# A change to a kernel

A Trainium2 kernel in Tile for eight cores. Each change is traced through the code before it is run; then its result is given, and at the end why.

## The inputs

From the reference program:

~~~python
kernel_name = 'mk_sandwich_d1_jaxref_r4_185ccd'
_drawn_inputs = setup_float32
def setup_float32(seed: int=0):
    np.random.seed(seed)
    _w = jnp.asarray
    def _L0_attn_setup():
        import jax, jax.numpy as jnp
        import numpy as np
        EMBED = 1024
        HEADS = 16
        HEAD_DIM = EMBED // HEADS
        ROT = 64
        B, S = (1, 512)
        MASK_VAL = -1000000000.0
        def _rotate_every_two(x):
            r = jnp.stack((x[..., 1::2], x[..., ::2]), axis=-1)
            return r.reshape(x.shape)
        def _fixed_pos_embedding(seq_len, rot_dim):
            inv_freq = 1.0 / 10000.0 ** (jnp.arange(0, rot_dim, 2, dtype=jnp.float32) / rot_dim)
            t = jnp.arange(seq_len, dtype=jnp.float32)
            sinusoid = jnp.einsum('i,j->ij', t, inv_freq)
            return (jnp.sin(sinusoid), jnp.cos(sinusoid))
        def _apply_rotary(x, sin, cos):
            sin = jnp.repeat(sin[None, :, None, :], 2, axis=3)
            cos = jnp.repeat(cos[None, :, None, :], 2, axis=3)
            return x * cos + _rotate_every_two(x) * sin
        key = jax.random.key(0)
        ks = jax.random.split(key, 5)
        sc = 0.02
        return {'hidden_states': jax.random.normal(ks[0], (B, S, EMBED), jnp.float32), 'Wq': jax.random.normal(ks[1], (EMBED, EMBED), jnp.float32) * sc, 'Wk': jax.random.normal(ks[2], (EMBED, EMBED), jnp.float32) * sc, 'Wv': jax.random.normal(ks[3], (EMBED, EMBED), jnp.float32) * sc, 'Wo': jax.random.normal(ks[4], (EMBED, EMBED), jnp.float32) * sc}
    _L0_attn_in = _L0_attn_setup()
    def _L0_ffn_setup():
        import jax, jax.numpy as jnp
        import numpy as np
        ALPHA = 32
        R = 16
        SCALING = ALPHA / R
        key = jax.random.key(0)
        k1, k2, k3, k4 = jax.random.split(key, 4)
        B_, S, D = (4, 512, 1024)
        H, r, O = (8, R, 1024)
        x = jax.random.normal(k1, (B_, S, D), dtype=jnp.float32)
        A = jax.random.normal(k2, (H, r, D), dtype=jnp.float32) * 0.02
        Bm = jax.random.normal(k3, (H, O, r), dtype=jnp.float32) * 0.02
        Wr = jax.random.normal(k4, (H, D), dtype=jnp.float32) * 0.02
        br = jnp.zeros((H,), dtype=jnp.float32)
        return {'x': x, 'A': A, 'B': Bm, 'Wr': Wr, 'br': br}
    _L0_ffn_in = _L0_ffn_setup()
    _d = {'L0_attn_hidden_states': _L0_attn_in['hidden_states'], 'L0_attn_Wq': _L0_attn_in['Wq'], 'L0_attn_Wk': _L0_attn_in['Wk'], 'L0_attn_Wv': _L0_attn_in['Wv'], 'L0_attn_Wo': _L0_attn_in['Wo'], 'L0_ffn_A': _L0_ffn_in['A'], 'L0_ffn_B': _L0_ffn_in['B'], 'L0_ffn_Wr': _L0_ffn_in['Wr'], 'L0_ffn_br': _L0_ffn_in['br']}
    _x0 = _d['L0_attn_hidden_states']
    _d['L0_attn_hidden_states'] = jax.random.normal(jax.random.fold_in(jax.random.key(0), 1), (4, 512, 1024), dtype=_x0.dtype)
    del _x0
    return _d
def setup_float32(seed=0):
    import zlib
    import numpy as np
    out = dict(_drawn_inputs(seed))
    spreads = {'L0_ffn_br': (0.0, 0.1)}
    factors = {}
    for name, (base, spread) in spreads.items():
        noise = np.random.default_rng([zlib.crc32(name.encode()), seed]).standard_normal(out[name].shape)
        drawn = base * np.exp(spread * noise) if base else spread * noise
        out[name] = jnp.asarray(drawn.astype(out[name].dtype))
    for name, factor in factors.items():
        out[name] = (out[name] * factor).astype(out[name].dtype)
    return out
def setup_inputs():
    return {k: jnp.asarray(v).astype(jnp.bfloat16) for k, v in setup_float32(0).items()}
~~~

## The kernel

This version passes the check below.

~~~python
import numpy as np
import ml_dtypes
from concourse import bass, mybir
from concourse.libnrt import (
    PhysicalAddress,
    get_dma_mask_from_physical,
    logical_to_physical_core_id,
)
ACT = mybir.ActivationFunctionType
OP = mybir.AluOpType
AX = mybir.AxisListType
ET = mybir.EngineType
BF = mybir.dt.bfloat16
F32 = mybir.dt.float32
EPS = 1e-5
NEG = -1.0e30
def input_shard_spec():
    return {
        "L0_attn_hidden_states": (("core_a", "core_b"), None, None),
        "L0_attn_Wq": (None, "hbm"),
        "L0_attn_Wk": (None, "hbm"),
        "L0_attn_Wv": (None, "hbm"),
    }
def _rope_table():
    inv = (1.0 / 10000.0 ** (np.arange(0, 64, 2, dtype=np.float32) / 64)).astype(np.float32)
    ang = np.arange(512, dtype=np.float32)[:, None] * inv[None, :]
    s, c = np.sin(ang), np.cos(ang)
    tab = np.zeros((128, 512), np.float32)
    for p in range(128):
        i = (p % 64) // 2
        tab[p] = (c[:, i] + s[:, i]) if p % 2 == 0 else (c[:, i] - s[:, i])
    return 0.25 * tab
def _consts():
    eye = np.eye(128, dtype=np.float32)
    basis = np.zeros((128, 128), np.float32)
    for i in range(0, 128, 2):
        basis[i, i] = basis[i, i + 1] = basis[i + 1, i] = 1.0
        basis[i + 1, i + 1] = -1.0
    r = np.arange(64)
    half = np.where(r[None, :] <= r[:, None], 0.0, NEG)
    lhs0, lhs1 = np.zeros((64, 128)), np.zeros((64, 128))
    lhs0[r, r] = 1.0
    lhs1[r[:63], 64 + r[:63]] = 1.0
    lhs1[63, 0:64] = 1.0
    rhs1 = half.copy()
    rhs1[63] = NEG
    low = np.tile(np.concatenate([lhs0, lhs1, half, rhs1], axis=1), (2, 1))
    return np.concatenate([eye, basis, low], axis=1).astype(ml_dtypes.bfloat16)
def _perm():
    eye = np.eye(128, dtype=np.float32)
    return np.concatenate([eye, np.roll(eye, 64, axis=1)], axis=0).astype(ml_dtypes.bfloat16)
def _pair():
    q = np.arange(128)
    return np.where(q[:, None] % 64 == q[None, :] % 64, 0.5, 0.0).astype(np.float32)
def _route(arm, rank):
    ph = logical_to_physical_core_id(arm.logical - arm.logical % 8 + rank, arm.node_id_4)
    return dict(
        pid=PhysicalAddress.from_phys(ph).pnc,
        routing_id=arm.pa.rid,
        dma_engine_mask=get_dma_mask_from_physical(arm.pa.phys, ph),
    )
def _engines(arm, src, dst):
    base = arm.logical - arm.logical % 8
    ps = logical_to_physical_core_id(base + src, arm.node_id_4)
    pd = logical_to_physical_core_id(base + dst, arm.node_id_4)
    return bin(get_dma_mask_from_physical(ps, pd)).count("1")
def kernel(tc, ins, outs):
    nc = tc.nc
    out = outs[0].ap().flatten_outer_dims()
    consts_d = nc.inline_tensor(_consts())
    rope_d = nc.inline_tensor(_rope_table())
    perm_d = nc.inline_tensor(_perm())
    pair_d = nc.inline_tensor(_pair())
    drams = dict(consts=consts_d, rope=rope_d, perm=perm_d, pair=pair_d)
    with (
        tc.sbuf_pool(name="w", bufs=1) as w,
        tc.sbuf_pool(name="wk", bufs=2) as wk,
        tc.sbuf_pool(name="sm", bufs=4) as sm,
        tc.psum_pool(name="ps", bufs=1) as ps,
    ):
        arecv = [w.tile([128, 4, 64], BF, name=f"arecv{t}") for t in range(4)]
        recv = [w.tile([128, 8, 512], BF, name=f"recv{t}") for t in range(4)]
        with tc.collective(
            replica_groups=[list(range(8))],
            shared_outs=[t[:] for t in arecv + recv],
            sems=8,
        ) as cc:
            _Kernel(tc, nc, ins, out, drams, w, wk, sm, ps, arecv, recv, cc).order()
class _Kernel:
    def __init__(self, tc, nc, ins, out, drams, w, wk, sm, ps, arecv, recv, cc):
        self.tc, self.nc, self.ins, self.out, self.d = tc, nc, ins, out, drams
        self.w, self.wk, self.sm, self.ps = w, wk, sm, ps
        self.arecv, self.recv, self.cc = arecv, recv, cc
    def load(self):
        nc, w, ins = self.nc, self.w, self.ins
        x = ins["L0_attn_hidden_states"]
        pid = nc.sync.partition_id()
        h = pid % 2
        self.xt = xt = w.tile([128, 4, 1024], BF, name="xt")
        self.cst = cst = w.tile([128, 5, 128], BF, name="cst")
        self.wv = w.tile([128, 8, 512], BF, name="wv")
        self.wkk = w.tile([128, 8, 512], BF, name="wkk")
        self.wq = w.tile([128, 8, 512], BF, name="wq")
        self.wo = w.tile([128, 8, 1024], BF, name="wo")
        self.rope = w.tile([128, 512], F32, name="rope")
        self.perm = w.tile([128, 128], BF, name="perm")
        self.pair = w.tile([128, 128], F32, name="pair")
        self.xo = w.tile([128, 4, 512], BF, name="xo")
        self.bn = w.tile([128, 8, 128], BF, name="bn")
        self.an = w.tile([128, 1024], BF, name="an")
        self.wrn = w.tile([8, 1024], BF, name="wrn")
        self.brb = w.tile([128, 8], BF, name="brb")
        nc.scalar.preload_act_table_set("natural_log_exp_and_others")
        for t in range(2):
            nc.sync.dma_start(out=xt[:, t, :], in_=x[0, t * 128:(t + 1) * 128, :])
        nc.scalar.dma_start(out=cst[:], in_=self.d["consts"][:, :].rearrange("p (a c) -> p a c", a=5))
        v = ins["L0_attn_Wv"][:, :].rearrange("(k p) c -> p k c", p=128)
        for g in range(2):
            nc.sync.dma_start(out=self.wv[:, g * 4:(g + 1) * 4, :], in_=v[:, g * 4:(g + 1) * 4, :])
        for g in range(2):
            for tile, name in ((self.wkk, "L0_attn_Wk"), (self.wq, "L0_attn_Wq")):
                v = ins[name][:, :].rearrange("(k p) c -> p k c", p=128)
                nc.sync.dma_start(out=tile[:, :, g * 256:(g + 1) * 256], in_=v[:, :, g * 256:(g + 1) * 256])
            if g == 0:
                nc.sync.dma_start(out=self.rope[:], in_=self.d["rope"][:, :])
                for t in range(2, 4):
                    nc.sync.dma_start(out=xt[:, t, :], in_=x[0, t * 128:(t + 1) * 128, :])
        nc.sync.dma_start(out=self.an[:], in_=ins["L0_ffn_A"][:, :, :].rearrange("h r d -> (h r) d"))
        nc.sync.dma_start(out=self.wrn[:], in_=ins["L0_ffn_Wr"][:, :])
        nc.sync.dma_start(out=self.bn[:], in_=ins["L0_ffn_B"][:, :, :].rearrange("h (p i) r -> p h (i r)", p=128))
        nc.sync.dma_start(out=self.brb[:], in_=ins["L0_ffn_br"][:].unsqueeze(0).to_broadcast([128, 8]))
        nc.sync.dma_start(out=self.perm[:], in_=self.d["perm"][bass.ds(h * 128, 128), :])
        wod = ins["L0_attn_Wo"]
        for g in range(2):
            row = h * 512 if g == 0 else 512 - h * 512
            nc.sync.dma_start(
                out=self.wo[:, g * 4:(g + 1) * 4, :],
                in_=wod[bass.ds(row, 512), :].rearrange("(k p) c -> p k c", p=128),
            )
        nc.sync.dma_start(out=self.pair[:], in_=self.d["pair"][:, :])
        for t in range(4):
            for g in range(2):
                nc.sync.dma_start(out=self.xo[g * 64:(g + 1) * 64, t, :],
                                  in_=x[0, bass.ds(h * 64 + t * 128, 64), g * 512:(g + 1) * 512])
        self.ident, self.basis = cst[:, 0, :], cst[:, 1, :]
        self.eps = w.tile([128, 1], F32, name="eps")
        nc.gpsimd.memset(self.eps[:], EPS)
        self.leps = w.tile([128, 1], F32, name="leps")
        nc.gpsimd.memset(self.leps[:], float(np.log(EPS / 256.0)))
        self.vt = w.tile([128, 4, 512], BF, name="vt")
        self.xnT = w.tile([128, 8, 512], BF, name="xnT")
        self.kqT = w.tile([128, 4, 2, 512], BF, name="kqT")
    def bank(self, tag, shape, dt=F32, bufs=1):
        return self.ps.tile(shape, dt, name=tag, bufs=bufs)
    def wide(self, shape):
        self.turn += 1
        return self.bank("kq" if self.turn > 8 else ("kq", "y", "pp")[self.turn % 3], shape)
    def tr(self, shape):
        return self.ps.tile(shape, BF, name="tr")
    def rsqrt(self, v, scale, bias):
        nc = self.nc
        lg = self.sm.tile([128, 1], F32, name="lg")
        nc.scalar.activation(lg[:], v, ACT.Ln, bias=bias, scale=scale)
        rs = self.sm.tile([128, 1], F32, name="rs")
        nc.scalar.activation(rs[:], lg[:], ACT.Exp, scale=-0.5)
        return rs[:], lg[:]
    def ln_stats(self, t):
        nc, sm, xt = self.nc, self.sm, self.xt
        st = sm.tile([128, 2, 6], F32, name="st")
        for g in range(2):
            nc.vector.bn_stats(st[:, g, :], xt[:, t, g * 512:(g + 1) * 512])
        mv = sm.tile([128, 2], F32, name="mv")
        nc.vector.bn_aggr(mv[:], st[:])
        r, _ = self.rsqrt(mv[:, 1:2], 1.0, self.eps[:])
        xn = self.xn[t] = self.wk.tile([128, 1024], BF, name="xn", bufs=4)
        nc.vector.tensor_scalar(xn[:], xt[:, t, :], mv[:, 0:1], r, op0=OP.subtract, op1=OP.mult)
    def ln_flip(self, t):
        nc, xn = self.nc, self.xn[t]
        tr = self.tr([128, 8, 128])
        for c in range(8):
            nc.tensor.transpose(tr[:, c, :], xn[:, c * 128:(c + 1) * 128], self.ident)
        nc.vector.tensor_copy(self.xnT[:, :, t * 128:(t + 1) * 128], tr[:])
    def vproj(self, t):
        nc = self.nc
        p = self.wide([128, 512])
        for c in range(8):
            nc.tensor.matmul(p[:], self.xnT[:, c, t * 128:(t + 1) * 128], self.wv[:, c, :], start=c == 0, stop=c == 7)
        nc.scalar.copy(self.vt[:, t, :], p[:])
    def kq_mm(self, j, u):
        nc = self.nc
        p = self.wide([128, 2, 256])
        for i, wt in enumerate((self.wkk, self.wq)):
            for c in range(8):
                nc.tensor.matmul(p[:, i, :], wt[:, c, j * 128:(j + 1) * 128], self.xnT[:, c, u * 256:(u + 1) * 256],
                                 start=c == 0, stop=c == 7)
        raw = self.wk.tile([128, 2, 256], BF, name="kqraw")
        nc.scalar.copy(raw[:], p[:])
        self.kqp[j, u] = p, raw
    def kq_rot(self, j, u):
        nc = self.nc
        p, raw = self.kqp.pop((j, u))
        nc.tensor.matmul(p[:].rearrange("p a b -> p (a b)"), self.basis, raw[:].rearrange("p a b -> p (a b)"),
                         start=True, stop=True)
        nc.vector.tensor_tensor(self.kqT[:, j, :, u * 256:(u + 1) * 256], p[:],
                                self.rope[:, u * 256:(u + 1) * 256].unsqueeze(1).to_broadcast([128, 2, 256]),
                                op=OP.mult)
    def scores(self, t, j):
        nc, kqT = self.nc, self.kqT
        if j == 0:
            self.ssum[t] = self.w.tile([128, 8], F32, name=f"ssum{t}")
        nk = 128 * (t + 1)
        s = [self.bank("s", [128, 512], bufs=3) for _ in range(2)]
        for e in range(2):
            r = slice(64 * e, 64 * e + 64)
            nc.tensor.matmul(s[e][:, 0:nk], kqT[r, j, 1, t * 128:(t + 1) * 128], kqT[r, j, 0, 0:nk],
                             start=True, stop=False, skip_group_check=True)
        for half in range(2):
            for e in range(2):
                r = slice(64 * e, 64 * e + 64)
                c0 = nk - 128 + 64 * half
                nc.tensor.matmul(s[e][:, c0:c0 + 64], self.cst[r, 2 + half, :],
                                 self.cst[r, 4, half * 64:(half + 1) * 64], start=False, stop=True,
                                 skip_group_check=True)
        p = self.wk.tile([128, 2, 512], BF, name="p", bufs=3)
        for e in range(2):
            nm = self.sm.tile([128, 1], F32, name="nm")
            nc.vector.tensor_reduce(nm[:], s[e][:, 0:nk], axis=AX.X, op=OP.max, negate=True)
            nc.scalar.activation(p[:, e, 0:nk], s[e][:, 0:nk], ACT.Exp, bias=nm[:],
                                 accum_out=self.ssum[t][:, 2 * j + e:2 * j + e + 1])
        self.probs[t, j] = p
    def flip(self, t, j):
        nc = self.nc
        p = self.probs.pop((t, j))
        tr = self.tr([128, 2, 4, 128])
        for e in range(2):
            for k in range(t + 1):
                nc.tensor.transpose(tr[:, e, k, :], p[:, e, k * 128:(k + 1) * 128], self.ident)
        pT = self.wk.tile([128, 2, 4, 128], BF, name="pT", bufs=3)
        if t > 1 and j % 2:
            nc.scalar.copy(pT[:, :, 0:t + 1, :], tr[:, :, 0:t + 1, :])
        else:
            nc.vector.tensor_copy(pT[:, :, 0:t + 1, :], tr[:, :, 0:t + 1, :])
        self.flips[t, j] = pT
    def values(self, t, j):
        nc = self.nc
        if j == 0:
            self.otok[t] = self.w.tile([128, 8, 64], BF, name=f"otok{t}")
        av = self.bank("av", [128, 2, 64])
        pT = self.flips.pop((t, j))
        for e in range(2):
            hd = 2 * j + e
            for k in range(t + 1):
                nc.tensor.matmul(av[:, e, :], pT[:, e, k, :], self.vt[:, k, hd * 64:(hd + 1) * 64],
                                 start=k == 0, stop=k == t, skip_group_check=True)
        rec = self.sm.tile([128, 2, 1], F32, name="rec")
        nc.vector.reciprocal(rec[:, :, 0], self.ssum[t][:, 2 * j:2 * j + 2])
        nc.vector.tensor_tensor(self.otok[t][:, 2 * j:2 * j + 2, :], av[:], rec[:].to_broadcast([128, 2, 64]),
                                op=OP.mult)
    def attn_close(self, t):
        nc, w = self.nc, self.w
        otok = self.otok[t]
        ot = otok[:].rearrange("p h d -> p (h d)")
        p = self.ps.tile([128, 4, 128], F32, name="tr")
        for c in range(4):
            nc.tensor.matmul(p[:, c, :], ot[:, c * 128:(c + 1) * 128], self.perm[:], start=True, stop=True,
                             skip_group_check=True)
        asend = w.tile([128, 4, 64], BF, name=f"asend{t}")
        aown = w.tile([128, 4, 64], BF, name=f"aown{t}")
        nc.vector.tensor_copy(asend[:], p[:, :, 64:128])
        nc.scalar.copy(aown[:], p[:, :, 0:64])
        return asend, aown
    def wo_center(self):
        nc, w = self.nc, self.w
        sums = w.tile([128, 8], F32, name="wosum")
        nm = w.tile([128, 8], F32, name="womean")
        for c in range(8):
            junk = self.wk.tile([128, 1024], BF, name="junk")
            nc.scalar.activation(junk[:], self.wo[:, c, :], ACT.Copy, accum_out=sums[:, c:c + 1])
            nc.vector.tensor_scalar(nm[:, c:c + 1], sums[:, c:c + 1], 1.0 / 1024.0, None, op0=OP.mult)
            nc.vector.tensor_scalar(self.wo[:, c, :], self.wo[:, c, :], nm[:, c:c + 1], None, op0=OP.subtract)
            yield
    def prepare(self):
        nc, w = self.nc, self.w
        self.aw = aw = w.tile([128, 8, 136], BF, name="aw")
        self.bm = bm = w.tile([128, 1024], BF, name="bm")
        mus = []
        for n, src in ((128, self.an), (8, self.wrn)):
            sm_ = w.tile([n, 1], F32, name=f"asum{n}")
            junk = self.wk.tile([128, 1024], BF, name="junk")
            nc.scalar.activation(junk[0:n, :], src[:], ACT.Copy, accum_out=sm_[:])
            mu = w.tile([n, 1], F32, name=f"amu{n}")
            nc.vector.tensor_scalar(mu[:], sm_[:], 1.0 / 1024.0, None, op0=OP.mult)
            nc.vector.tensor_scalar(src[:], src[:], mu[:], None, op0=OP.subtract)
        bp = w.tile([128, 8, 8, 16], BF, name="bp")
        nc.gpsimd.tensor_copy(bp[:], self.bn[:].rearrange("p h (i r) -> p i h r", i=8))
        yield
        for n, src, col in ((128, self.an, 0), (8, self.wrn, 128)):
            tr = self.tr([128, 8, n])
            for c in range(8):
                nc.tensor.transpose(tr[:, c, :], src[:, c * 128:(c + 1) * 128], self.ident[0:n, 0:n])
            nc.vector.tensor_copy(aw[:, :, col:col + n], tr[:])
            yield
        mv = w.tile([128, 4, 2], F32, name="xomv")
        for t in range(4):
            st = self.sm.tile([128, 1, 6], F32, name="sto")
            nc.vector.bn_stats(st[:, 0, :], self.xo[:, t, :])
            nc.vector.bn_aggr(mv[:, t, :], st[:])
        yield
        p = self.bank("pp", [128, 8])
        nc.tensor.matmul(p[:], self.pair[:], mv[:].rearrange("p a b -> p (a b)"), start=True, stop=True)
        self.nmx = w.tile([128, 8], F32, name="nmx")
        nc.vector.tensor_scalar(self.nmx[:], p[:], -1.0, None, op0=OP.mult)
        tr = self.tr([128, 8, 128])
        for i in range(8):
            nc.tensor.transpose(tr[:, i, :], bp[:, i, :, :].rearrange("p h r -> p (h r)"), self.ident)
        bsum = w.tile([128, 1], F32, name="bsum")
        braw = w.tile([128, 8, 128], BF, name="braw")
        nc.scalar.activation(braw[:], tr[:], ACT.Copy, accum_out=bsum[:])
        bmu = w.tile([128, 1], F32, name="bmu")
        nc.vector.tensor_scalar(bmu[:], bsum[:], 1.0 / 1024.0, None, op0=OP.mult)
        nc.vector.tensor_scalar(bm[:].rearrange("q (p i) -> q i p", i=8), braw[:], bmu[:], None, op0=OP.subtract)
        yield
        yield
        tr = self.tr([128, 8, 128])
        for c in range(8):
            nc.tensor.transpose(tr[:, c, :], bm[:, c * 128:(c + 1) * 128], self.ident)
        bT = w.tile([128, 8, 128], BF, name="bT")
        nc.vector.tensor_copy(bT[:], tr[:])
        yield
        g = self.bank("pp", [128, 128])
        for c in range(8):
            nc.tensor.matmul(g[:], bT[:, c, :], bT[:, c, :], start=c == 0, stop=c == 7)
        self.gram = w.tile([128, 2, 128], BF, name="gram")
        nc.vector.tensor_copy(self.gram[:, 0, :], g[:])
        nc.vector.tensor_tensor(self.gram[:, 1, :], g[:], self.gram[:, 0, :], op=OP.subtract)
    def sumsq(self, src, bias, p):
        nc = self.nc
        sq = self.sm.tile([128, 1], F32, name="sq")
        junk = self.wk.tile([128, 512], BF, name="junk2")
        nc.scalar.activation(junk[:], src, ACT.Square, bias=bias, accum_out=sq[:])
        nc.tensor.matmul(p, self.pair[:], sq[:], start=True, stop=True, skip_group_check=True)
        return p
    def post(self, t, aown):
        nc, sm, wk = self.nc, self.sm, self.wk
        yt, pt = (("y", "pp"), ("y", "pp"), ("kq", "s"), ("s", "s"))[t]
        nb = 3 if yt == "s" else 1
        y = self.bank(yt, [128, 512], bufs=nb)[:]
        pp = self.bank(pt, [128, 512], bufs=3 if pt == "s" else 1)[:]
        for c in range(8):
            src = aown if c < 4 else self.arecv[t]
            for g in range(2):
                nc.tensor.matmul(y[g * 64:(g + 1) * 64, :], src[:, c % 4, :], self.wo[:, c, g * 512:(g + 1) * 512],
                                 start=c == 0, stop=c == 7, skip_group_check=True)
        yield
        v1 = self.sumsq(y, 0.0, pp[:, 0:1])
        r1, _ = self.rsqrt(v1, 1.0 / 512.0, self.eps[:])
        yield
        x1 = wk.tile([128, 512], BF, name="x1")
        nc.vector.scalar_tensor_tensor(x1[:], y, r1, self.xo[:, t, :], op0=OP.mult, op1=OP.add)
        tr = self.bank(yt, [128, 4, 128], BF, nb)
        for c in range(4):
            nc.tensor.transpose(tr[:, c, :], x1[:, c * 128:(c + 1) * 128], self.ident)
        x1T = wk.tile([128, 4, 128], BF, name="x1T")
        nc.vector.tensor_copy(x1T[:], tr[:])
        yield
        r2, l2 = self.rsqrt(self.sumsq(x1[:], self.nmx[:, 2 * t:2 * t + 1], pp[:, 1:2]), 1.0 / 512.0, self.eps[:])
        w2 = sm.tile([128, 1], F32, name="w2")
        nc.scalar.activation(w2[:], l2, ACT.Exp, bias=self.leps[:])
        lw = pp[:, 8:144]
        for c in range(8):
            for dup in range(2):
                nc.tensor.matmul(lw[dup * 64:(dup + 1) * 64, :], x1T[:, c % 4, (c // 4) * 64:(c // 4 + 1) * 64],
                                 self.aw[:, c, :], start=c == 0, stop=c == 7, skip_group_check=True)
        z = sm.tile([128, 8], F32, name="z")
        nc.vector.scalar_tensor_tensor(z[:], lw[:, 128:136], r2, self.brb[:], op0=OP.mult, op1=OP.add)
        nz = sm.tile([128, 1], F32, name="nz")
        nc.vector.tensor_reduce(nz[:], z[:], axis=AX.X, op=OP.max, negate=True)
        ez = sm.tile([128, 8, 1], F32, name="ez")
        sz = sm.tile([128, 1], F32, name="sz")
        nc.scalar.activation(ez[:, :, 0], z[:], ACT.Exp, bias=nz[:], accum_out=sz[:])
        lo = wk.tile([128, 8, 16], BF, name="lo")
        nc.vector.tensor_tensor(lo[:], lw[:, 0:128].rearrange("p (h r) -> p h r", h=8),
                                ez[:].to_broadcast([128, 8, 16]), op=OP.mult)
        lof = lo[:].rearrange("p h r -> p (h r)")
        e3 = sm.tile([128, 1], F32, name="e3")
        nc.gpsimd.tensor_scalar(e3[:], sz[:], sz[:], w2[:], op0=OP.mult, op1=OP.mult)
        yield
        trl = self.bank(yt, [128, 128], BF, nb)
        nc.tensor.transpose(trl[:], lof, self.ident)
        loT = wk.tile([128, 128], BF, name="loT")
        nc.vector.tensor_copy(loT[:], trl[:])
        yield
        u = pp[:, 144:272]
        for i in range(2):
            nc.tensor.matmul(u, loT[:], self.gram[:, i, :], start=i == 0, stop=i == 1, skip_group_check=True)
        f = self.bank(yt, [128, 512], bufs=nb)[:]
        for g in range(2):
            nc.tensor.matmul(f[g * 64:(g + 1) * 64, :], loT[:, g * 64:(g + 1) * 64], self.bm[:, g * 512:(g + 1) * 512],
                             start=True, stop=True, skip_group_check=True)
        junk = wk.tile([128, 128], F32, name="junk3")
        q = sm.tile([128, 1], F32, name="q")
        nc.vector.tensor_tensor_reduce(junk[:], u, lof, 1.0, 0.0, OP.mult, OP.add, q[:])
        r3, _ = self.rsqrt(q[:], 1.0 / 1024.0, e3[:])
        nc.vector.scalar_tensor_tensor(self.recv[t][:, 0, :], f, r3, x1[:], op0=OP.mult, op1=OP.add)
    def exchange(self, xt=None, asend=None, gts=()):
        nc, cc = self.nc, self.cc
        outv = self.out.rearrange("(b t h k) c -> t k b h c", b=4, t=4, h=2)
        for arm in self.tc.SwitchCoreId([ET.Pool, ET.SP, ET.Activation] if gts else [ET.Pool]):
            r = arm.logical % 8
            if asend is not None:
                cc.remote_dma(self.arecv[xt][:], asend[:], remote_sem=cc.sems[xt], **_route(arm, r ^ 1))
                cc.wait_inc(cc.sems[xt], _engines(arm, r ^ 1, r), acquire=[self.arecv[xt][:]])
            for gt in gts:
                rv = self.recv[gt]
                if r:
                    cc.remote_dma(rv[:, r, :], rv[:, 0, :], remote_sem=cc.sems[4 + gt], **_route(arm, 0))
                    continue
                cc.wait_inc(cc.sems[4 + gt], sum(_engines(arm, q, 0) for q in range(1, 8)), acquire=[rv[:, 1:8, :]])
                for n in range(4):
                    g, hh = n // 2, n % 2
                    eng = nc.scalar if g and gt == 3 else nc.sync
                    eng.dma_start(out=outv[gt, :, :, hh, g * 512:(g + 1) * 512],
                                  in_=rv[g * 64:(g + 1) * 64, hh::2, :])
    def warm(self, n):
        if not n:
            return
        d = self.bank("tr", [128, 512])
        for _ in range(n):
            self.nc.tensor.matmul(d[:], self.dummy[:, 0:128], self.dummy[:], start=True, stop=True,
                                  skip_group_check=True)
    def order(self):
        self.kqp, self.probs, self.flips, self.ssum, self.otok, self.alive, self.posts = {}, {}, {}, {}, {}, [], []
        self.turn, self.xn = 0, {}
        self.dummy = self.w.tile([128, 512], BF, name="dummy")
        self.nc.vector.memset(self.dummy[:], 0.0)
        self.load()
        with self.tc.manual_schedule(engines={ET.PE, ET.Activation}):
            self.first()
        self.rest()
    def first(self):
        self.warm(11)
        for t in range(2):
            self.ln_stats(t)
        for t in range(2):
            self.ln_flip(t)
        for t in range(2):
            self.vproj(t)
        self.kq_mm(0, 0)
        for t in range(2, 4):
            self.ln_stats(t)
        self.kq_mm(1, 0)
        self.kq_rot(0, 0)
        self.kq_mm(2, 0)
        self.kq_rot(1, 0)
        for n in range(7):
            self.step(n)
    def advance(self):
        for g in list(self.posts):
            if next(g, self) is self:
                self.posts.remove(g)
    def rest(self):
        for n in range(7, 19):
            self.step(n)
        with self.tc.manual_schedule(engines={ET.PE}):
            while len(self.posts) > 1:
                self.advance()
                self.warm(1)
            self.exchange(gts=[2])
            while self.posts:
                self.advance()
                self.warm(2)
        self.exchange(gts=[3])
    def fill(self, n):
        if n in (1, 2):
            self.ln_flip(n + 1)
            if n == 1:
                self.kq_rot(3, 0)
            self.vproj(n + 1)
        kq = {0: (3, 0), 4: (0, 1), 6: (1, 1), 8: (2, 1), 10: (3, 1)}.get(n)
        if kq:
            self.kq_mm(*kq)
        rot = {0: (2, 0), 5: (0, 1), 7: (1, 1), 9: (2, 1), 11: (3, 1)}.get(n)
        if rot:
            self.kq_rot(*rot)
        if n == 1:
            self.centering = self.wo_center()
            self.posts.append(self.prepare())
        if n >= 1:
            next(self.centering, None)
        for _ in range(1 if n < 8 or n > 14 else 2):
            self.advance()
    def step(self, n):
        its = [(0, 0), (0, 1), (0, 2), (0, 3), (1, 0), (1, 1), (1, 2), (1, 3), (2, 0), (2, 1), (3, 0), (2, 2), (2, 3),
               (3, 1), (3, 2), (3, 3)]
        if n < 16:
            self.scores(*its[n])
        if 2 <= n < 18:
            self.flip(*its[n - 2])
        self.fill(n)
        if n >= 3:
            t, j = its[n - 3]
            self.values(t, j)
            if j == 3:
                asend, aown = self.attn_close(t)
                self.exchange(t, asend, [t - 2] if t >= 2 else [])
                self.alive.append((t, aown))
        if self.alive and (not self.posts or self.alive[0][0] >= 2):
            self.posts.append(self.post(*self.alive.pop(0)))
~~~

## The check

Each version is built for the chip and then run in the instruction-level simulator with its race detector on. The run must end, and the outputs must be finite and agree with the reference within bounds. A version can fail by a data race, a semaphore race, a deadlock, NaN or inf, wrong values, a read of memory that it has not written, or a refusal by the build. The simulator fills memory that was never written with NaN and refuses most reads of bytes that still belong to an earlier tile. Tile gives a tile its slot at its first write; tiles of one tag take their slots in the order in which the code first writes them, while other ready work may be reordered; a deadlock over slots is found when the kernel is built. The race detector takes semaphore waits and drains, with what follows from them, as order. Queue order serves between TensorE's matmuls and transposes, except in the row-tile case below; on another engine it does not order a compute instruction's write after an earlier compute instruction's read, whatever the distance. It also counts as data races, when nothing orders them, two engines on one PSUM bank and 32-partition quadrant, reads included; two matmuls from different row tiles of one tiling mode into one bank and quadrant; and two Pool instructions in which different Q7 cores both read or both write the same 16 partitions, the cores being counted from each operand's start partition. A wait on an engine's compute instruction covers its earlier compute instructions. Most reads of SBUF or PSUM bytes last written under another tensor's name are refused, padding included.

## Change 1, to the kernel above

~~~diff
--- before.py
+++ after.py
@@ -176,7 +176,7 @@
         nc.vector.tensor_scalar(xn[:], xt[:, t, :], mv[:, 0:1], r, op0=OP.subtract, op1=OP.mult)
     def ln_flip(self, t):
         nc, xn = self.nc, self.xn[t]
-        tr = self.tr([128, 8, 128])
+        tr = self.bank("av" if t % 2 else "tr", [128, 8, 128], BF)
         for c in range(8):
             nc.tensor.transpose(tr[:, c, :], xn[:, c * 128:(c + 1) * 128], self.ident)
         nc.vector.tensor_copy(self.xnT[:, :, t * 128:(t + 1) * 128], tr[:])
@@ -271,14 +271,18 @@
         return asend, aown
     def wo_center(self):
         nc, w = self.nc, self.w
-        sums = w.tile([128, 8], F32, name="wosum")
         nm = w.tile([128, 8], F32, name="womean")
-        for c in range(8):
-            junk = self.wk.tile([128, 1024], BF, name="junk")
-            nc.scalar.activation(junk[:], self.wo[:, c, :], ACT.Copy, accum_out=sums[:, c:c + 1])
-            nc.vector.tensor_scalar(nm[:, c:c + 1], sums[:, c:c + 1], 1.0 / 1024.0, None, op0=OP.mult)
-            nc.vector.tensor_scalar(self.wo[:, c, :], self.wo[:, c, :], nm[:, c:c + 1], None, op0=OP.subtract)
+        for g in range(2):
+            c4 = slice(4 * g, 4 * g + 4)
+            part = w.tile([128, 4, 512], F32, name="wopart")
+            nc.gpsimd.tensor_tensor(part[:], self.wo[:, c4, 0:512], self.wo[:, c4, 512:1024], op=OP.add)
+            for n in (256, 128, 64):
+                nc.gpsimd.tensor_tensor(part[:, :, 0:n], part[:, :, 0:n], part[:, :, n:2 * n], op=OP.add)
             yield
+            nc.vector.tensor_reduce(nm[:, c4], part[:, :, 0:64], axis=AX.X, op=OP.add)
+            nc.vector.tensor_scalar(nm[:, c4], nm[:, c4], 1.0 / 1024.0, None, op0=OP.mult)
+            for c in range(4 * g, 4 * g + 4):
+                nc.vector.tensor_scalar(self.wo[:, c, :], self.wo[:, c, :], nm[:, c:c + 1], None, op0=OP.subtract)
     def prepare(self):
         nc, w = self.nc, self.w
         self.aw = aw = w.tile([128, 8, 136], BF, name="aw")
@@ -342,11 +346,13 @@
         return p
     def post(self, t, aown):
         nc, sm, wk = self.nc, self.sm, self.wk
-        yt, pt = (("y", "pp"), ("y", "pp"), ("kq", "s"), ("s", "s"))[t]
+        yt, pt = (("s", "s"), ("y", "pp"), ("y", "pp"), ("kq", "s"))[t]
         nb = 3 if yt == "s" else 1
         y = self.bank(yt, [128, 512], bufs=nb)[:]
         pp = self.bank(pt, [128, 512], bufs=3 if pt == "s" else 1)[:]
         for c in range(8):
+            if c == 4:
+                yield
             src = aown if c < 4 else self.arecv[t]
             for g in range(2):
                 nc.tensor.matmul(y[g * 64:(g + 1) * 64, :], src[:, c % 4, :], self.wo[:, c, g * 512:(g + 1) * 512],
@@ -421,10 +427,10 @@
                     eng = nc.scalar if g and gt == 3 else nc.sync
                     eng.dma_start(out=outv[gt, :, :, hh, g * 512:(g + 1) * 512],
                                   in_=rv[g * 64:(g + 1) * 64, hh::2, :])
-    def warm(self, n):
+    def warm(self, n, tag="tr"):
         if not n:
             return
-        d = self.bank("tr", [128, 512])
+        d = self.bank(tag, [128, 512], bufs=3 if tag == "s" else 1)
         for _ in range(n):
             self.nc.tensor.matmul(d[:], self.dummy[:, 0:128], self.dummy[:], start=True, stop=True,
                                   skip_group_check=True)
@@ -438,11 +444,12 @@
             self.first()
         self.rest()
     def first(self):
-        self.warm(11)
+        self.warm(11, "s")
         for t in range(2):
             self.ln_stats(t)
-        for t in range(2):
-            self.ln_flip(t)
+        self.ln_flip(0)
+        self.warm(3, "s")
+        self.ln_flip(1)
         for t in range(2):
             self.vproj(t)
         self.kq_mm(0, 0)
@@ -465,33 +472,38 @@
             while len(self.posts) > 1:
                 self.advance()
                 self.warm(1)
-            self.exchange(gts=[2])
+            self.exchange(gts=[3])
             while self.posts:
                 self.advance()
                 self.warm(2)
-        self.exchange(gts=[3])
+        self.exchange(gts=[0])
     def fill(self, n):
-        if n in (1, 2):
-            self.ln_flip(n + 1)
-            if n == 1:
-                self.kq_rot(3, 0)
-            self.vproj(n + 1)
-        kq = {0: (3, 0), 4: (0, 1), 6: (1, 1), 8: (2, 1), 10: (3, 1)}.get(n)
-        if kq:
-            self.kq_mm(*kq)
-        rot = {0: (2, 0), 5: (0, 1), 7: (1, 1), 9: (2, 1), 11: (3, 1)}.get(n)
-        if rot:
-            self.kq_rot(*rot)
+        if n == 0:
+            self.kq_mm(3, 0)
+            self.kq_rot(2, 0)
+            self.ln_flip(2)
         if n == 1:
+            self.ln_flip(3)
+            self.kq_rot(3, 0)
+            self.kq_mm(0, 1)
             self.centering = self.wo_center()
+        if n == 2:
+            self.vproj(2)
+            self.kq_rot(0, 1)
+        if n == 4:
+            self.vproj(3)
             self.posts.append(self.prepare())
-        if n >= 1:
+        if n in (3, 5, 7):
+            self.kq_mm((n - 1) // 2, 1)
+        if n in (4, 6, 8):
+            self.kq_rot((n - 2) // 2, 1)
+        if n in (1, 4, 7):
             next(self.centering, None)
-        for _ in range(1 if n < 8 or n > 14 else 2):
+        for _ in range(1 if n < 4 or n > 14 else 2):
             self.advance()
     def step(self, n):
-        its = [(0, 0), (0, 1), (0, 2), (0, 3), (1, 0), (1, 1), (1, 2), (1, 3), (2, 0), (2, 1), (3, 0), (2, 2), (2, 3),
-               (3, 1), (3, 2), (3, 3)]
+        its = [(1, 0), (1, 1), (1, 2), (1, 3), (2, 0), (2, 1), (2, 2), (3, 0), (2, 3), (3, 1), (3, 2), (0, 0), (3, 3),
+               (0, 1), (0, 2), (0, 3)]
         if n < 16:
             self.scores(*its[n])
         if 2 <= n < 18:
@@ -502,7 +514,7 @@
             self.values(t, j)
             if j == 3:
                 asend, aown = self.attn_close(t)
-                self.exchange(t, asend, [t - 2] if t >= 2 else [])
+                self.exchange(t, asend, {3: [1], 0: [2]}.get(t, []))
                 self.alive.append((t, aown))
-        if self.alive and (not self.posts or self.alive[0][0] >= 2):
+        if self.alive and (not self.posts or self.alive[0][0] in (0, 3)):
             self.posts.append(self.post(*self.alive.pop(0)))
~~~

### Trace

1. The diff, hunk by hunk.
- `ln_flip`: the transpose tile takes PSUM tag "av" for odd t and "tr" for even t.
- `wo_center`: the ScalarE sums become Pool adds in `wopart` (tag in `w`, [128, 4, 512] F32), a VectorE reduce into `nm`, then the subtractions; there are two yields in place of eight.
- `post`: tags by t become (s,s), (y,pp), (y,pp), (kq,s); a yield comes before c == 4.
- `warm`: takes a tag; "s" has 3 buffers.
- `first`: 11 warm matmuls on "s", `ln_flip(0)`, 3 more on "s", `ln_flip(1)`.
- `rest`: the last two exchanges are gts=[3] and gts=[0].
- `fill`: a new timetable for `ln_flip`, `vproj`, `kq_mm`, `kq_rot`, centering and posts.
- `step`: `its` starts with t=1 and ends with t=0; exchange and post conditions follow.

2. `ln_flip` on "av". One bank is [128, 8, 128] BF = 2048 bytes per partition, exactly 2 KiB. The calls are t=1 in `first` and t=3 in `fill(1)`. Each tile is released by its own VectorE copy. The first `values` call is at n=3, so "av" is only wanted again later in the code. This place closes.

3. `wo_center` operands. The Pool adds read `self.wo` and write `part`, both in SBUF, so the ban on Pool in PSUM is not met. In place, n=256 adds columns 256:512 to 0:256, then 128, then 64; disjoint halves. The reduce over 64 columns gives [128, 4] = `nm[:, c4]`. Each Q7 core keeps its own 16 partitions through all operands. `part` is 8 KiB per partition. With g=1 the same tag is taken again, after the reduce of g=0 in the code. `next` runs at n=1, 4 and 7; the third resumes after the second yield and finishes c=4..7. The first post that reads `wo` cannot start before t=1 closes at n=6, and is advanced in `fill(7)` after `next(self.centering, None)`. Closed.

4. `warm` on "s" in `first`. The two tiles are in a tag of three buffers, and no reader keeps them. `scores(1,0)` then wants two. Nothing is held.

5. PSUM turns, by hand. `wide` does `self.turn += 1` and picks `"kq" if self.turn > 8 else ("kq", "y", "pp")[self.turn % 3]`, each tag with one buffer.
- `vproj(0)`: turn 1, y. `vproj(1)`: turn 2, pp.
- `kq_mm(0,0)`: 3, kq. `kq_mm(1,0)`: 4, y; `kq_rot(0,0)` frees kq. `kq_mm(2,0)`: 5, pp; `kq_rot(1,0)` frees y.
- n=0: `kq_mm(3,0)`: 6, kq; `kq_rot(2,0)` frees pp.
- n=1: `kq_rot(3,0)` frees kq; `kq_mm(0,1)`: 7, y.
- n=2: `vproj(2)`: 8, pp; `kq_rot(0,1)` frees y.
- n=3: `kq_mm(1,1)`, since (3-1)//2 = 1: turn 9, kq.
- n=4: `vproj(3)`: turn 10, kq.

6. Does turn 10 find "kq" free? The tile of turn 9 is kept in `self.kqp[1, 1] = p, raw`. Its last accesses are in `kq_rot(1, 1)`: a matmul with `self.basis` into `p`, then the VectorE multiply that reads `p`. In `fill(4)` the text runs `if n == 4: self.vproj(3)` first, and only afterwards `if n in (4, 6, 8): self.kq_rot((n - 2) // 2, 1)`, which for n=4 is `kq_rot(1,1)`. So the new kq tile is first written while the old one still has a PE writer and a VectorE reader ahead in the code.

7. Can the rotation matmul be moved ahead of `vproj(3)`? `first` runs `for n in range(7): self.step(n)`, and `first` is called inside `with self.tc.manual_schedule(engines={ET.PE, ET.Activation})`. Step 4 is inside it, so the PE keeps the written order: the matmuls of `vproj(3)`, then the matmul of `kq_rot(1,1)`. The slot of "kq" is released once all accessors of the turn-9 tile are done, and one of them stands behind `vproj(3)` on the PE. `vproj(3)` waits for the slot, the rotation waits for its turn on the PE: a cycle. Nothing on another engine breaks it, since the VectorE multiply needs the rotated result.

8. Is the count sound against the code before the change? There turn 7 and 8 are `vproj(2)` and `vproj(3)`, turn 9 is `kq_mm(0,1)` at n=4, rotated at n=5, and turn 10 is `kq_mm(1,1)` at n=6. Each kq tile is rotated before the next is taken. The new timetable places a `vproj` between a `kq_mm` and its `kq_rot` on one tag past turn 8.

9. The remaining timetable. `step` calls `self.scores(*its[n])` before `self.fill(n)`.
- `scores(2,0)` at n=4 needs `kqT[:, 0, :, 256:384]`; `kq_rot(0,1)` wrote it at n=2. Fine.
- `scores(2,1)` at n=5 needs j=1; `kq_rot(1,1)` is in `fill(4)`. Fine in text order.
- `scores(2,2)` at n=6 reads `kqT[r, 2, 1, 256:384]`. `kq_rot(2,1)` stands in `fill(6)`, after that read, and no other line writes those bytes. That is a second fault: the read would see unwritten memory.
- `scores(2,3)` at n=8 has the same relation to `kq_rot(3,1)` in `fill(8)`.

10. The others, briefly. `values(2,0)` at n=7 reads `vt` tile 2, copied at n=2; `values(3,0)` at n=10 reads tile 3, projected at n=4. `exchange` sends gts 1 when t=3 closes, 2 when t=0 closes, then 3 and 0, so each of the four goes once, with its own semaphore `cc.sems[4 + gt]`. No count changes there.

11. Weighing. Two faults stand. The unwritten `kqT` columns can only show when the simulator executes `scores(2,2)`. The slot cycle on "kq" lies in the PE order that the manual schedule fixes, so it holds on every schedule, and a cycle over slots is found while the kernel is built, before anything is executed. The forecast is therefore a deadlock between `vproj(3)` and `kq_rot(1,1)`, with the unwritten read behind it.

Verdict before the run: it deadlocks (chance of passing: 2 in 100).

### Result

The version deadlocked.

~~~text
concourse.bass_interp.DeadlockException: Deadlock detected!
Tile kq_544 (needed by I-545, InstMatmult from kernel.py::187) is waiting for a slot of tag 'kq' (without tag= or offset=, a tile's tag is its name) of pool 'ps' (bufs=1); all of that tag's slots are held by kq_493.
If the tiles on a line above must be live at the same time, raise bufs= for their tag or give some of them another tag.
Core 0, ins I-546, InstMatmult from kernel.py::187 deadlocked waiting for instruction I-545, InstMatmult from kernel.py::187 to start in instruction I-546
Core 0, ins I-547, InstMatmult from kernel.py::187 deadlocked waiting for instruction I-546, InstMatmult from kernel.py::187 to start in instruction I-547
Core 0, ins I-553, InstTensorCopy from kernel.py::188 deadlocked waiting for instruction I-552, InstMatmult from kernel.py::187 to complete in instruction I-553
Core 0, ins I-554, InstMatmult from kernel.py::202 deadlocked waiting for instruction I-552, InstMatmult from kernel.py::187 to start in instruction I-554
Core 0, ins I-555, InstTensorTensor from kernel.py::204 deadlocked waiting for instruction I-554, InstMatmult from concourse/kernels
~~~

## Trying a fix

Steps 6 and 7 found it: kq_544, first written by I-545 of `vproj(3)` (line 187), needs the slot of kq_493, while I-554 of `kq_rot(1, 1)` (line 202) stands behind I-552. Rotations one `fill` earlier free it and also cure step 9's reads.

~~~diff
--- before.py
+++ after.py
@@ -494,8 +494,8 @@
             self.vproj(3)
             self.posts.append(self.prepare())
+        if n in (2, 4, 6):
+            self.kq_mm(n // 2, 1)
         if n in (3, 5, 7):
-            self.kq_mm((n - 1) // 2, 1)
-        if n in (4, 6, 8):
-            self.kq_rot((n - 2) // 2, 1)
+            self.kq_rot((n - 1) // 2, 1)
         if n in (1, 4, 7):
             next(self.centering, None)
~~~

Turn 9 is rotated at n=3, before `vproj(3)` takes turn 10; turns 11 and 12 are rotated at n=5 and n=7. Rotations of j=2 and j=3 now precede `scores(2,2)` at n=6 and `scores(2,3)` at n=8. At n=4, turn 11 follows turn 10's ScalarE copy, written earlier. Posts 1, 2, 3 and 0 finish before their exchanges. No space is added; the remaining risk is a hidden fault in the new post order or Pool sums. Chance of passing: 85 in 100.

The patched version passed the check.

The run confirms that the shifted conditions free "kq" in time and that no fault shows behind it; the patched version was not run on a chip. The patch cures both faults by order alone; it keeps the whole change, with the last three calls of `kq_mm` and of `kq_rot` each one `fill` earlier. For the slot alone, `vproj(3)` could instead follow `kq_rot(1, 1)` in `fill(4)`. Neither the unwritten columns nor any hunk was tested alone.

## Why change 1 failed

A tag's slot returns only when every accessor of its old tile is done; where a manual schedule fixes an engine's order, no such accessor may stand behind the new tile's first write. The message shows the wait for the slot. Before the change each "kq" tile that `kq_mm` filled was rotated before the next was taken. The second rule is that `scores` may read only `kqT` columns that an earlier `kq_rot` wrote; there too each rotation came first.

On a chip. The build stops while the instructions are being ordered, so no program exists and nothing reaches a chip.

The trace in hindsight. The forecast was right, by the true cause. Steps 5 to 7 decided it.

Step 3 is false in "and is advanced in `fill(7)`". `prepare` has seven yields and gets two advances per step from n=4, so it ends in `fill(7)`; the t=1 post is appended after that and first advanced in `fill(8)`. The order against the centering still holds.

The second fault of step 9 is real in the printed code, but the deadlock came first and no run shows it alone. The patched version lacks it: `kq_rot(2, 1)` stands at n=5, before `scores(2, 2)` at n=6, and `kq_rot(3, 1)` at n=7, before `scores(2, 3)` at n=8.

To carry over. When a change re-times producers and last users of tiles that share a tag's slots under a manual order, number the tiles by first write. Check that no use of the tile whose slot is needed stands behind the new tile's first write, on the same engine or through a chain of waits. Check also that each read, such as that of `scores`, follows the write of its bytes, here by `kq_rot`.
